# A change to a kernel

A Trainium2 kernel in Tile for eight cores. Each change is traced through the code before it is run; then its result is given, and at the end why.

## The inputs

From the reference program:

~~~python
kernel_name = 'mk_prb_d1_jaxref_r8_49486a'
~~~

The reference program's inputs, by name, type and shape, before any split over the cores:

~~~text
L0_attn_hidden_states: bfloat16 [2, 1024, 512]
L0_attn_up_w: bfloat16 [128, 512]
L0_attn_gate_w: bfloat16 [128, 512]
L0_attn_local_point: bfloat16 [128]
L0_attn_local_approx_output: bfloat16 [512, 128]
L0_attn_fuse_weight: bfloat16 [512, 128, 6]
L0_attn_discount_factor: bfloat16 [6]
L0_attn_ffn_gate_w: bfloat16 [1248, 512]
L0_attn_ffn_up_w: bfloat16 [1248, 512]
L0_attn_ffn_down_w: bfloat16 [512, 1248]
L0_ffn_w_gate: bfloat16 [1376, 512]
L0_ffn_w_up: bfloat16 [1376, 512]
L0_ffn_w_down: bfloat16 [512, 1376]
L0_ffn_s_gate: bfloat16 [1]
L0_ffn_s_up: bfloat16 [1]
L0_ffn_s_down: bfloat16 [1]
~~~

## The kernel

This version passes the check below.

~~~python
import math
from contextlib import ExitStack
import concourse.bass as bass
import concourse.masks as masks
from concourse import mybir
from concourse.libnrt import PhysicalAddress, get_dma_mask_from_physical, logical_to_physical_core_id
AX = ("core_a", "core_b", "hbm")
BF = mybir.dt.bfloat16
F32 = mybir.dt.float32
I16 = mybir.dt.int16
A = mybir.AluOpType
ACTF = mybir.ActivationFunctionType
XAX = mybir.AxisListType.X
ET = mybir.EngineType
H = 512
KT = 4
F1 = 1248
F2 = 1376
CH = 344
S7 = math.sqrt(7.0)
EPS = 1e-5
GROUP = [list(range(8))]
def input_shard_spec():
    return {"L0_attn_hidden_states": (None, AX, None)}
def kernel(tc, ins, outs):
    nc = tc.nc
    out = outs[0]
    x_d = ins["L0_attn_hidden_states"]
    V, S, G, P = nc.vector, nc.scalar, nc.gpsimd, nc.tensor
    def after(later, earlier):
        tc.add_manual_dep(
            later.ins, earlier.ins.name,
            mybir.DependencyInfo(mybir.DependencyClass.Sync, mybir.DependencyReason.DATA),
            reason="order",
        )
    with ExitStack() as es:
        wp = es.enter_context(tc.sbuf_pool(name="wp", bufs=1))
        sp = es.enter_context(tc.sbuf_pool(name="sp", bufs=1))
        rot = es.enter_context(tc.sbuf_pool(name="rot", bufs=3))
        tip = es.enter_context(tc.sbuf_pool(name="tip", bufs=4))
        work = es.enter_context(tc.psum_pool(name="work", bufs=4))
        accp = es.enter_context(tc.psum_pool(name="accp", bufs=2))
        d2p = es.enter_context(tc.psum_pool(name="d2p", bufs=2))
        es.enter_context(tc.manual_schedule(engines={ET.PE, ET.Activation, ET.DVE, ET.SP, ET.Pool}))
        def wt(shape, dt, name):
            return wp.tile(shape, dt, name=name)
        def st(shape, name, dt=F32):
            return sp.tile(shape, dt, name=name)
        SH = F2 * H // 8
        SHF = SH // 128
        xb = wt([128, 2, H], BF, "xb")
        shard = wt([128, 3, SHF], BF, "shard")
        gnat = wt([128, H], BF, "gnat")
        unat = wt([128, H], BF, "unat")
        lnat = wt([128, 4, 128], BF, "lnat")
        fnat = wt([128, 4, 768], BF, "fnat")
        tb = st([128, 2], "tb")
        V.memset(tb[:], 0.0)
        S.activation(tb[:, 1:2], tb[:, 0:1], ACTF.Silu)
        first = nc.sync.dma_start(out=xb[:, 0, :], in_=x_d[0, :, :])
        nc.scalar.dma_start(out=xb[:, 1, :], in_=x_d[1, :, :])
        for arm in tc.SwitchCoreId([ET.Activation], n=128):
            r = int(arm.logical) % 8
            for i, k in enumerate(("L0_ffn_w_gate", "L0_ffn_w_up", "L0_ffn_w_down")):
                nc.scalar.dma_start(
                    out=shard[:, i, :],
                    in_=ins[k][:, :].flatten()[r * SH : (r + 1) * SH].rearrange("(p f) -> p f", p=128),
                )
        after(nc.sync.dma_start(out=gnat[:], in_=ins["L0_attn_gate_w"][:, :]), first)
        nc.sync.dma_start(out=unat[:], in_=ins["L0_attn_up_w"][:, :])
        f_src = ins["L0_attn_fuse_weight"].rearrange("(h p a) s g -> h p a (s g)", h=2, a=2)
        nc.sync.dma_start(out=fnat[:, 0:2, :], in_=f_src[0])
        wz = wt([128, 512], BF, "wz")
        V.memset(wz[:].bitcast(F32), 0.0)
        ones = st([128, 128], "ones")
        V.memset(ones[:], 1.0)
        ident = st([128, 128], "ident", BF)
        masks.make_identity(nc, ident[:])
        mhalf = st([128, 2], "mhalf")
        G.memset(mhalf[:], -0.5)
        ecst = st([128, 6], "ecst")
        G.memset(ecst[:], math.e)
        lp = st([128, 1], "lp", BF)
        disc = st([128, 6], "disc", BF)
        G.dma_start(out=disc[:], in_=ins["L0_attn_discount_factor"][:].partition_broadcast(128))
        G.dma_start(out=lp[:], in_=ins["L0_attn_local_point"].rearrange("(p o) -> p o", o=1))
        ones_b = st([128, 2], "ones_b", BF)
        V.memset(ones_b[:], 1.0)
        def ptile():
            return work.tile([128, KT, 128], BF, name="pt", tag="w")
        gtT = wt([128, KT, 128], BF, "gtT")
        upT = wt([128, KT, 128], BF, "upT")
        def gu_tr(src):
            pt = ptile()
            for k in range(KT):
                P.transpose(pt[:, k, :], src[:, 128 * k : 128 * k + 128], ident[:])
            return pt
        warm = work.tile([128, 512], F32, name="warm", tag="w")
        def warmup(n):
            for _ in range(n):
                P.matmul(warm[:], lhsT=wz[:, 0:128], rhs=wz[:], start=True, stop=True)
        warmup(8)
        P.matmul(warm[:, 0:160], lhsT=wz[:, 0:128], rhs=wz[:, 0:160], start=True, stop=True)
        allp = st([128, 8, 6], "allp")
        with tc.collective(replica_groups=GROUP, shared_outs=[allp[:]], sems=1) as cc:
            stt = st([128, 2, 6], "stt")
            mv = st([128, 2, 2], "mv")
            ve = st([128, 2], "ve")
            rstd = st([128, 2], "rstd")
            rm = st([128, 6], "rm")
            cm = st([128, 6], "cm")
            lpf = st([128, 1], "lpf")
            junk = wt([128, H], BF, "junk")
            part = st([128, 6], "part")
            G.memset(part[:], 0.0)
            junk2 = wt([128, SHF], BF, "junk2")
            absw = wt([128, 2, SHF], BF, "absw")
            pss = d2p.tile([128, 2], F32, name="pss", tag="d2")
            sa = st([128, 2], "sa")
            xn = wt([128, 2, H], BF, "xn")
            def abs_dev(t):
                S.activation(
                    junk[:], xb[:, t, :], ACTF.Abs, scale=-1.0, bias=mv[:, t, 0:1], accum_out=sa[:, t : t + 1]
                )
            def eps_pow(t):
                V.tensor_scalar(ve[:, t : t + 1], mv[:, t, 1:2], EPS, None, A.add)
                G.tensor_tensor(rstd[:, t : t + 1], ve[:, t : t + 1], mhalf[:, t : t + 1], A.pow)
            def abs_act(i, a, b, c):
                S.activation(junk2[:, a:b], shard[:, i, a:b], ACTF.Abs, accum_out=part[:, c : c + 1])
            def abs_pe(i, a, b, c):
                n = b - a
                op = V.tensor_scalar(
                    absw[:, c, 0:n].bitcast(I16), shard[:, i, a:b].bitcast(I16), 0x7FFF, None, A.bitwise_and
                )
                full = list(range(0, n - n % 128, 128))
                for k in full[:1] + [n - n % 128] + full[1:]:
                    m = min(128, n - k)
                    P.matmul(
                        pss[0:m, c : c + 1], lhsT=absw[:, c, k : k + m], rhs=ones_b[:, 0:1],
                        start=k == 0, stop=k == full[-1],
                    )
                return op
            V.bn_stats(out=stt[:, 0, :], in_=xb[:, 0, :])
            V.bn_aggr(out=mv[:, 0, :], in_=stt[:, 0, :])
            V.bn_stats(out=stt[:, 1, :], in_=xb[:, 1, :])
            eps_pow(0)
            V.bn_aggr(out=mv[:, 1, :], in_=stt[:, 1, :])
            V.tensor_scalar(rm[:, 0:1], disc[:, 0:1], -1.0, None, A.mult)
            abs_act(0, 0, SHF, 0)
            abs_pe(1, 0, SHF, 0)
            eps_pow(1)
            abs_act(2, 0, SHF // 2, 4)
            V.tensor_tensor(rm[:, 1:6], disc[:, 0:5], disc[:, 1:6], A.subtract)
            V.tensor_copy(lpf[:], lp[:])
            mid = abs_pe(2, SHF // 2, SHF, 1)
            for t in range(2):
                V.tensor_scalar(
                    xn[:, t, :], xb[:, t, :], mv[:, t, 0:1], rstd[:, t : t + 1], A.subtract, A.mult
                )
            S.copy(part[:, 2:6:3], pss[:])
            after(nc.sync.dma_start(
                out=lnat[:], in_=ins["L0_attn_local_approx_output"].rearrange("(p a) s -> p a s", a=4)
            ), mid)
            nc.sync.dma_start(out=fnat[:, 2:4, :], in_=f_src[1])
            cc.remote_dma_broadcast_einops(allp[:], part[:], remote_sem=cc.sems[0], repeat="R p f -> S p R f")
            cc.wait_inc(cc.sems[0], 16, acquire=[allp[:]])
        G.tensor_tensor(cm[:], ecst[:], rm[:], A.pow)
        sc3 = st([128, 3], "sc3", BF)
        for i, k in enumerate(("L0_ffn_s_gate", "L0_ffn_s_up", "L0_ffn_s_down")):
            G.dma_start(out=sc3[:, i : i + 1], in_=ins[k][:].partition_broadcast(128))
        xnT = wt([128, KT, 256], BF, "xnT")
        fT = {(h, g): wt([128, 2, 256], BF, "fT%d%d" % (h, g)) for h in range(2) for g in (0, 2, 4)}
        laoT = wt([128, H], BF, "laoT")
        fv = fnat[:].rearrange("p a (s g) -> p a g s", g=6)
        def lao_tr():
            pt = ptile()
            for a in range(4):
                P.transpose(pt[:, a, :], lnat[:, a, :], ident[:])
            S.copy(laoT[:].rearrange("s (p a) -> s a p", a=4), pt[:])
        def fuse_tr(h, g):
            pt = ptile()
            for i in range(4):
                P.transpose(pt[:, i, :], fv[:, 2 * h + i % 2, g + i // 2, :], ident[:])
            S.copy(
                fT[h, g][:].rearrange("s g (p a) -> s g a p", a=2),
                pt[:].rearrange("s (g a) p -> s g a p", a=2),
            )
        def xn_tr(t):
            pt = ptile()
            for k in range(KT):
                P.transpose(pt[:, k, :], xn[:, t, 128 * k : 128 * k + 128], ident[:])
            V.tensor_copy(xnT[:, :, 128 * t : 128 * t + 128], pt[:])
        S.copy(gtT[:], gu_tr(gnat)[:])
        xn_tr(0)
        S.copy(upT[:], gu_tr(unat)[:])
        xn_tr(1)
        ga = d2p.tile([128, 256], F32, name="ga", tag="d2")
        ua = work.tile([128, 256], F32, name="ua", tag="w")
        for dst, w in ((ga, gtT), (ua, upT)):
            for t in range(2):
                for k in range(KT):
                    P.matmul(
                        dst[:, 128 * t : 128 * t + 128], lhsT=w[:, k, :], rhs=xnT[:, k, 128 * t : 128 * t + 128],
                        start=k == 0, stop=k == KT - 1,
                    )
        beta = st([128, 2], "beta")
        qsx = st([128, 2], "qsx")
        tot = st([128, 3], "tot")
        dl = wt([128, 256], F32, "dl")
        abs_dev(0)
        abs_dev(1)
        V.tensor_scalar(dl[:], ga[:], lpf[:], None, A.subtract)
        V.scalar_tensor_tensor(beta[:], sa[:], 1.0 / H, rstd[:], A.mult, A.mult)
        V.tensor_scalar(qsx[:], beta[:], EPS, None, A.add)
        V.reciprocal(qsx[:], qsx[:])
        f1g = wt([128, KT, F1], BF, "f1g")
        f1u = wt([128, KT, F1], BF, "f1u")
        f1d = wt([128, 10, H], BF, "f1d")
        f2g = wt([128, KT, F2], BF, "f2g")
        f2u = wt([128, KT, F2], BF, "f2u")
        f2d = wt([128, 11, H], BF, "f2d")
        qb = wt([128, 2, 1408], BF, "qb")
        qT = wt([128, 2, 11, 128], BF, "qT")
        T = nc.sync.dma_start_transpose
        for a, b in ((0, 688), (688, 1376)):
            for w, k in ((f2g, "L0_ffn_w_gate"), (f2u, "L0_ffn_w_up")):
                T(out=w[:, :, a:b], in_=ins[k][a:b, :])
        T(out=f1g[:], in_=ins["L0_attn_ffn_gate_w"][:, :])
        T(out=f1u[:], in_=ins["L0_attn_ffn_up_w"][:, :])
        T(out=f1d[:, 0:5, :], in_=ins["L0_attn_ffn_down_w"][:, 0:640])
        dk = wt([128, 256], F32, "dk")
        tm = wt([128, 7, 256], BF, "tm")
        xqi = wt([128, 2, H], I16, "xqi")
        xq = wt([128, 2, H], BF, "xq")
        xqT = wt([128, KT, 256], BF, "xqT")
        wm = st([128, 3], "wm")
        rs = st([128, 3], "rs")
        gcuc = st([128, 2, 2], "gcuc")
        gc, uc = gcuc[:, 0, :], gcuc[:, 1, :]
        auc = st([128, 2], "auc")
        def power(m):
            V.scalar_tensor_tensor(
                tm[:, m + 1, :], tm[:, m, :], cm[:, m : m + 1], (dk if m == 4 else dl)[:], A.mult, A.mult
            )
        S.copy(tm[:, 0, :], ua[:])
        keep = wt([128, 256], F32, "keep")
        S.activation(keep[:], dl[:], ACTF.Abs)
        power(0)
        nb = st([128, 1], "nb")
        V.scalar_tensor_tensor(qsx[:], qsx[:], S7, rstd[:], A.mult, A.mult)
        G.tensor_scalar(xqi[:, 0, :], xb[:, 0, :], mv[:, 0, 0:1], qsx[:, 0:1], A.subtract, A.mult)
        V.scalar_tensor_tensor(nb[:], mv[:, 1, 0:1], -1.0, qsx[:, 1:2], A.mult, A.mult)
        power(1)
        power(2)
        V.scalar_tensor_tensor(dk[:], keep[:], 2.5, dl[:], A.is_le, A.mult)
        fuse_tr(0, 0)
        fuse_tr(0, 2)
        fuse_tr(0, 4)
        lao_tr()
        acc = [[p.tile([128, 256], F32, name="acc%d" % t, tag=tag) for p, tag in ((accp, "acc"), (d2p, "d2"))] for t in range(2)]
        def attn(g, h):
            w = laoT[:, 256 * h : 256 * h + 256] if g == 0 else fT[h, (g - 1) & ~1][:, (g - 1) & 1, :]
            for t in range(2):
                P.matmul(acc[t][h][:], lhsT=tm[:, g, 128 * t : 128 * t + 128], rhs=w, start=g == 1, stop=g == 6)
        fuse_tr(1, 0)
        attn(1, 0)
        attn(0, 0)
        psw = work.tile([128, 48], F32, name="psw", tag="w")
        P.matmul(psw[:], lhsT=ones[:], rhs=allp[:].rearrange("p r c -> p (r c)"), start=True, stop=True)
        V.tensor_reduce(tot[:], psw[:].rearrange("p (r c q) -> p c r q", c=3, q=2), mybir.AxisListType.XY, A.add)
        V.tensor_scalar(wm[:], tot[:], 1.0 / (F2 * H), None, A.mult)
        power(3)
        V.tensor_scalar(rs[:], wm[:], EPS, None, A.add)
        power(4)
        V.reciprocal(rs[:], rs[:])
        V.tensor_scalar(xq[:, 0, :], xqi[:, 0, :], -8.0, 7.0, A.max, A.min)
        G.tensor_tensor(wm[:], wm[:], sc3[:], A.mult)
        G.tensor_scalar(gc, beta[:], wm[:, 0:1], None, A.mult)
        G.tensor_scalar(uc, beta[:], wm[:, 1:2], None, A.mult)
        def ternA(w, i, act=False):
            n = w.shape[1] * w.shape[2]
            tmp = tip.tile([128, 1536], I16, name="ti")
            tv = tmp[:, 0:n].rearrange("p (a b) -> p a b", a=w.shape[1])
            if act:
                S.activation(tv, w, ACTF.Copy, scale=rs[:, i : i + 1])
            else:
                V.tensor_scalar(tv, w, rs[:, i : i + 1], None, A.mult)
            return tv
        def ternB(w, tv):
            V.tensor_scalar(w, tv, -1.0, 1.0, A.max, A.min)
        def tern2(w, i, c, act=(False, False)):
            ws = [w[:, :, CH * j : CH * j + CH] for j in (c, c + 1)]
            tv = [ternA(x, i, y) for x, y in zip(ws, act)]
            for x, y in zip(ws, tv):
                ternB(x, y)
        s2 = wt([128, 2, F2], F32, "s2")
        def f2mm(w, c, t):
            ps = work.tile([128, 512], F32, name="ps2", tag="w")
            for k in range(KT):
                P.matmul(
                    ps[:, 0:CH], lhsT=xqT[:, k, 128 * t : 128 * t + 128], rhs=w[:, k, CH * c : CH * c + CH],
                    start=k == 0, stop=k == KT - 1,
                )
            return ps
        def xq_tr(t):
            pt = ptile()
            for k in range(KT):
                P.transpose(pt[:, k, :], xq[:, t, 128 * k : 128 * k + 128], ident[:])
            S.copy(xqT[:, :, 128 * t : 128 * t + 128], pt[:])
        fuse_tr(1, 2)
        attn(2, 0)
        attn(3, 0)
        fuse_tr(1, 4)
        S.activation(xqi[:, 1, :], xb[:, 1, :], ACTF.Identity, scale=qsx[:, 1:2], bias=nb[:])
        attn(1, 1)
        attn(0, 1)
        attn(2, 1)
        attn(4, 0)
        attn(3, 1)
        attn(4, 1)
        xq_tr(0)
        attn(5, 0)
        attn(5, 1)
        rr = {}
        def gate_relu(c):
            for t in range(2):
                ps = f2mm(f2g, c, t)
                rr[c, t] = rot.tile([128, CH], F32, name="r2", bufs=6)
                S.activation(rr[c, t][:], ps[:, 0:CH], ACTF.Relu, scale=gc[:, t : t + 1])
        def gate_sq(c, pool=False):
            for t in range(2):
                dst, r = s2[:, t, CH * c : CH * c + CH], rr[c, t]
                if pool:
                    G.tensor_tensor(dst, r[:], r[:], A.mult)
                else:
                    S.activation(dst, r[:], ACTF.Square)
        G.memset(qb[:, :, 640:672], 0.0)
        oscl = st([128, 2], "oscl")
        mx = st([128, 2, 3], "mx")
        gam = st([128, 2], "gam")
        qs = st([128, 2], "qs")
        def up(c):
            cs = slice(CH * c, CH * c + CH)
            for t in range(2):
                ps = f2mm(f2u, c, t)
                V.tensor_tensor(s2[:, t, cs], ps[:, 0:CH], s2[:, t, cs], A.mult)
        def absmax(c0, c1, i):
            V.tensor_reduce(
                mx[:, :, i], s2[:, :, CH * c0 : CH * c1], XAX, A.max, apply_absolute_value=True
            )
        g0, g1 = f2g[:, :, 0:CH], f2g[:, :, CH : 2 * CH]
        ti0 = ternA(g0, 0)
        power(5)
        ternB(g0, ti0)
        V.tensor_scalar(xq[:, 1, :], xqi[:, 1, :], -8.0, 7.0, A.max, A.min)
        ti1 = ternA(g1, 0)
        xq_tr(1)
        attn(6, 0)
        attn(6, 1)
        ternB(g1, ti1)
        gate_relu(0)
        gate_sq(0, pool=True)
        tern2(f2u, 1, 0)
        gate_relu(1)
        gate_sq(1)
        tern2(f2g, 0, 2)
        up(0)
        up(1)
        tern2(f2u, 1, 2, act=(True, False))
        absmax(0, 2, 0)
        gate_relu(2)
        gate_relu(3)
        gate_sq(2)
        gate_sq(3, pool=True)
        V.scalar_tensor_tensor(auc[:], uc, -1.0, uc, A.mult, A.max)
        up(2)
        absmax(2, 3, 1)
        up(3)
        absmax(3, 4, 2)
        V.tensor_reduce(gam[:], mx[:], XAX, A.max)
        V.tensor_tensor(gam[:], gam[:], auc[:], A.mult)
        V.tensor_scalar(qs[:], gam[:], EPS, None, A.add)
        V.reciprocal(qs[:], qs[:])
        V.scalar_tensor_tensor(qs[:], qs[:], 127.0, uc, A.mult, A.mult)
        V.tensor_scalar(oscl[:], gam[:], wm[:, 2:3], 1.0 / 127.0, A.mult, A.mult)
        qi = [rot.tile([128, F2], I16, name="qi") for t in range(2)]
        def quantA(t, a, b):
            V.tensor_scalar(qi[t][:, a:b], s2[:, t, a:b], qs[:, t : t + 1], None, A.mult)
        def quantB(t):
            V.tensor_scalar(qb[:, t, 0:640], qi[t][:, 0:640], -128.0, 127.0, A.max, A.min)
            V.tensor_scalar(qb[:, t, 672:1408], qi[t][:, 640:F2], -128.0, 127.0, A.max, A.min)
        accs = [wt([128, H], F32, "accs%d" % t) for t in range(2)]
        h1 = wt([128, 10, 256], BF, "h1")
        def f2tern(a, b, act=False):
            return f2d[:, a:b, :], ternA(f2d[:, a:b, :], 2, act=act)
        def f1mm(w, i):
            ps = work.tile([128, 2, 256], F32, name="ps1", tag="w")
            for j in range(2):
                a = 128 * (2 * i + j)
                a = a if 2 * i + j < 5 else a - 32
                for k in range(KT):
                    P.matmul(ps[:, j, :], lhsT=w[:, k, a : a + 128], rhs=xnT[:, k, :], start=k == 0, stop=k == KT - 1)
            return ps
        sg = []
        for i in range(5):
            ps = f1mm(f1g, i)
            sg.append(rot.tile([128, 2, 256], F32, name="sg", bufs=5))
            S.activation(sg[i][:], ps[:], ACTF.Silu)
            if i == 1:
                S.activation(qi[1][:, 0:688], s2[:, 1, 0:688], ACTF.Copy, scale=qs[:, 1:2])
        quantA(0, 0, F2)
        quantB(0)
        quantA(1, 688, F2)
        quantB(1)
        T(out=f2d[:, 0:5, :], in_=ins["L0_ffn_w_down"][:, 0:640])
        T(out=qT[:, 0, :, :], in_=qb[:, 0, :])
        T(out=f2d[:, 5:11, :], in_=ins["L0_ffn_w_down"][:, 608:F2])
        T(out=f1d[:, 5:10, :], in_=ins["L0_attn_ffn_down_w"][:, 608:F1])
        T(out=qT[:, 1, :, :], in_=qb[:, 1, :])
        for i in range(5):
            ps = f1mm(f1u, i)
            V.tensor_tensor(h1[:, 2 * i : 2 * i + 2, :], ps[:], sg[i][:], A.mult)
            if i == 2:
                V.memset(h1[0:32, 5, :], 0.0)
                q0, q1 = f2tern(0, 2, True), f2tern(2, 5)
                ternB(*q1)
                ternB(*q0)
            if i < 2:
                for h in range(2):
                    S.copy(accs[i][:, 256 * h : 256 * h + 256], acc[i][h][:])
                G.tensor_tensor(accs[i][:], accs[i][:], xb[:, i, :], A.add)
        pieces = [(0, 0, 256), (0, 256, 512), (1, 0, 256), (1, 256, 512)]
        ev = []
        for i, (t, lo, hi) in enumerate(pieces):
            e = wt([128, 8, hi - lo], BF, "ev%d" % i)
            G.memset(e[:, 1:8, :].bitcast(F32), 0.0)
            ev.append(e)
        fin = []
        def f1down(i, j0, j1):
            t, lo, hi = pieces[i]
            if j0 == 0:
                fin.append(work.tile([128, hi - lo], F32, name="fin%d" % i, tag="w"))
            for j in range(j0, j1):
                P.matmul(
                    fin[i][:], lhsT=h1[:, j, 128 * t : 128 * t + 128], rhs=f1d[:, j, lo:hi],
                    start=j == 0, stop=j == 9,
                )
        def ffn2down(dst, t, lo, hi, j0=0, j1=11):
            for j in range(j0, j1):
                P.matmul(dst, lhsT=qT[:, t, j, :], rhs=f2d[:, j, lo:hi], start=j == 0, stop=j == 10)
        with tc.collective(replica_groups=GROUP, shared_outs=[e[:, 1:8, :] for e in ev], sems=len(pieces)) as cc:
            def send(i, own):
                e, sem = ev[i], cc.sems[i]
                t, lo, hi = pieces[i]
                for arm in tc.SwitchCoreId([ET.Pool, ET.SP], n=128):
                    lg = int(arm.logical)
                    r = lg % 8
                    mine = arm.pa.phys
                    def phys(rank):
                        return logical_to_physical_core_id(lg - r + rank, arm.node_id_4, trn_type="TRN2")
                    if r != 0:
                        pa = PhysicalAddress.from_phys(phys(0), node_id=arm.node_id_4)
                        cc.remote_dma(
                            e[:, r, :], e[:, 0, :], remote_sem=sem, pid=pa.pnc, routing_id=pa.rid,
                            dma_engine_mask=get_dma_mask_from_physical(mine, phys(0)),
                        )
                    else:
                        for k in own:
                            ot, a, b = pieces[k]
                            nc.sync.dma_start(out=out[ot, 0:128, a:b], in_=ev[k][:, 0, :])
                        if i == 0:
                            cc.wait_entry_barrier(synchronizes=[x[:, 1:8, :] for x in ev])
                        n = sum(bin(get_dma_mask_from_physical(phys(k), mine)).count("1") for k in range(1, 8))
                        cc.wait_inc(sem, n, acquire=[e[:, 1:8, :]])
                        nc.sync.dma_start(
                            out=out[t, 128:1024, lo:hi].rearrange("(r p) f -> p r f", p=128), in_=e[:, 1:8, :]
                        )
            def combine(src, t, lo, hi):
                V.scalar_tensor_tensor(
                    accs[t][:, lo:hi], src, oscl[:, t : t + 1], accs[t][:, lo:hi], A.mult, A.add
                )
            def add(dst, i):
                t, lo, hi = pieces[i]
                V.tensor_tensor(dst, fin[i][:], accs[t][:, lo:hi], A.add)
            for i in range(4):
                f1down(i, 0, 5)
            dh = [d2p.tile([128, 256], F32, name="dh%d" % i, tag="d2") for i in range(2)]
            for i in range(2):
                ffn2down(dh[i][:], *pieces[i], 0, 5)
            q1 = f2tern(7, 9, True)
            ternB(*f2tern(5, 7))
            q2 = f2tern(9, 11)
            ternB(*q1)
            ternB(*q2)
            for j in (5, 7, 9):
                for i in range(2):
                    ffn2down(dh[i][:], *pieces[i], j, j + 2)
            for i in range(2):
                combine(dh[i][:], *pieces[i])
            for i in range(2):
                f1down(i, 5, 10)
                add(ev[i][:, 0, :], i)
            send(0, (0, 1))
            for i in range(2, 4):
                t, lo, hi = pieces[i]
                f1down(i, 5, 10)
                add(accs[t][:, lo:hi], i)
            dh.append(accp.tile([128, 256], F32, name="dh2", tag="acc"))
            dh += [p.tile([128, 128], F32, name="dh3", tag=tag) for p, tag in ((d2p, "d2"), (accp, "acc"))]
            for d, i, a, b in ((dh[2], 2, 0, 256), (dh[3], 3, 0, 128), (dh[4], 3, 128, 256)):
                t, base, _ = pieces[i]
                cs = slice(base + a, base + b)
                ffn2down(d[:], t, cs.start, cs.stop)
                V.scalar_tensor_tensor(
                    ev[i][:, 0, a:b], d[:], oscl[:, t : t + 1], accs[t][:, cs], A.mult, A.add
                )
                if a == 0 and b < 256:
                    continue
                send(i - 1, (i,))
            send(3, ())
~~~

## The check

Each version is built for the chip and then run in the instruction-level simulator with its race detector on. The run must end, and the outputs must be finite and agree with the reference within bounds. A version can fail by a data race, a semaphore race, a deadlock, NaN or inf, wrong values, a read of memory that it has not written, or a refusal by the build. The simulator fills memory that was never written with NaN and refuses most reads of bytes that still belong to an earlier tile. Tile gives a tile its slot at its first write; tiles of one tag take their slots in the order in which the code first writes them, while other ready work may be reordered; a deadlock over slots is found when the kernel is built.

## Change 1, to the kernel above

~~~diff
--- before.py
+++ after.py
@@ -133,7 +133,7 @@
                     absw[:, c, 0:n].bitcast(I16), shard[:, i, a:b].bitcast(I16), 0x7FFF, None, A.bitwise_and
                 )
                 full = list(range(0, n - n % 128, 128))
-                for k in full[:1] + [n - n % 128] + full[1:]:
+                for k in full[:1] + [n - n % 128] * (n % 128 > 0) + full[1:]:
                     m = min(128, n - k)
                     P.matmul(
                         pss[0:m, c : c + 1], lhsT=absw[:, c, k : k + m], rhs=ones_b[:, 0:1],
@@ -142,6 +142,7 @@
                 return op
             V.bn_stats(out=stt[:, 0, :], in_=xb[:, 0, :])
             V.bn_aggr(out=mv[:, 0, :], in_=stt[:, 0, :])
+            abs_dev(0)
             V.bn_stats(out=stt[:, 1, :], in_=xb[:, 1, :])
             eps_pow(0)
             V.bn_aggr(out=mv[:, 1, :], in_=stt[:, 1, :])
@@ -149,10 +150,10 @@
             abs_act(0, 0, SHF, 0)
             abs_pe(1, 0, SHF, 0)
             eps_pow(1)
-            abs_act(2, 0, SHF // 2, 4)
+            abs_act(2, 0, SHF - 384, 4)
             V.tensor_tensor(rm[:, 1:6], disc[:, 0:5], disc[:, 1:6], A.subtract)
             V.tensor_copy(lpf[:], lp[:])
-            mid = abs_pe(2, SHF // 2, SHF, 1)
+            mid = abs_pe(2, SHF - 384, SHF, 1)
             for t in range(2):
                 V.tensor_scalar(
                     xn[:, t, :], xb[:, t, :], mv[:, t, 0:1], rstd[:, t : t + 1], A.subtract, A.mult
@@ -172,19 +173,20 @@
         fT = {(h, g): wt([128, 2, 256], BF, "fT%d%d" % (h, g)) for h in range(2) for g in (0, 2, 4)}
         laoT = wt([128, H], BF, "laoT")
         fv = fnat[:].rearrange("p a (s g) -> p a g s", g=6)
-        def lao_tr():
-            pt = ptile()
+        def lao_tr(pt):
             for a in range(4):
                 P.transpose(pt[:, a, :], lnat[:, a, :], ident[:])
-            S.copy(laoT[:].rearrange("s (p a) -> s a p", a=4), pt[:])
-        def fuse_tr(h, g):
-            pt = ptile()
+            S.copy(laoT[:].rearrange("s (p a) -> s a p", a=4), pt)
+        def fuse_tr(h, g, pt):
             for i in range(4):
                 P.transpose(pt[:, i, :], fv[:, 2 * h + i % 2, g + i // 2, :], ident[:])
             S.copy(
                 fT[h, g][:].rearrange("s g (p a) -> s g a p", a=2),
-                pt[:].rearrange("s (g a) p -> s g a p", a=2),
+                pt.rearrange("s (g a) p -> s g a p", a=2),
             )
+        def pair():
+            pt = work.tile([128, 2, KT, 128], BF, name="pt2", tag="w")
+            return pt[:, 0, :, :], pt[:, 1, :, :]
         def xn_tr(t):
             pt = ptile()
             for k in range(KT):
@@ -192,8 +194,9 @@
             V.tensor_copy(xnT[:, :, 128 * t : 128 * t + 128], pt[:])
         S.copy(gtT[:], gu_tr(gnat)[:])
         xn_tr(0)
+        xn_tr(1)
         S.copy(upT[:], gu_tr(unat)[:])
-        xn_tr(1)
+        abs_dev(1)
         ga = d2p.tile([128, 256], F32, name="ga", tag="d2")
         ua = work.tile([128, 256], F32, name="ua", tag="w")
         for dst, w in ((ga, gtT), (ua, upT)):
@@ -207,12 +210,8 @@
         qsx = st([128, 2], "qsx")
         tot = st([128, 3], "tot")
         dl = wt([128, 256], F32, "dl")
-        abs_dev(0)
-        abs_dev(1)
-        V.tensor_scalar(dl[:], ga[:], lpf[:], None, A.subtract)
-        V.scalar_tensor_tensor(beta[:], sa[:], 1.0 / H, rstd[:], A.mult, A.mult)
-        V.tensor_scalar(qsx[:], beta[:], EPS, None, A.add)
-        V.reciprocal(qsx[:], qsx[:])
+        psw = work.tile([128, 48], F32, name="psw", tag="w")
+        P.matmul(psw[:], lhsT=ones[:], rhs=allp[:].rearrange("p r c -> p (r c)"), start=True, stop=True)
         f1g = wt([128, KT, F1], BF, "f1g")
         f1u = wt([128, KT, F1], BF, "f1u")
         f1d = wt([128, 10, H], BF, "f1d")
@@ -228,6 +227,10 @@
         T(out=f1g[:], in_=ins["L0_attn_ffn_gate_w"][:, :])
         T(out=f1u[:], in_=ins["L0_attn_ffn_up_w"][:, :])
         T(out=f1d[:, 0:5, :], in_=ins["L0_attn_ffn_down_w"][:, 0:640])
+        beta = st([128, 2], "beta")
+        qsx = st([128, 2], "qsx")
+        tot = st([128, 3], "tot")
+        dl = wt([128, 256], F32, "dl")
         dk = wt([128, 256], F32, "dk")
         tm = wt([128, 7, 256], BF, "tm")
         xqi = wt([128, 2, H], I16, "xqi")
@@ -242,38 +245,52 @@
             V.scalar_tensor_tensor(
                 tm[:, m + 1, :], tm[:, m, :], cm[:, m : m + 1], (dk if m == 4 else dl)[:], A.mult, A.mult
             )
-        S.copy(tm[:, 0, :], ua[:])
-        keep = wt([128, 256], F32, "keep")
-        S.activation(keep[:], dl[:], ACTF.Abs)
-        power(0)
-        nb = st([128, 1], "nb")
-        V.scalar_tensor_tensor(qsx[:], qsx[:], S7, rstd[:], A.mult, A.mult)
-        G.tensor_scalar(xqi[:, 0, :], xb[:, 0, :], mv[:, 0, 0:1], qsx[:, 0:1], A.subtract, A.mult)
-        V.scalar_tensor_tensor(nb[:], mv[:, 1, 0:1], -1.0, qsx[:, 1:2], A.mult, A.mult)
-        power(1)
-        power(2)
-        V.scalar_tensor_tensor(dk[:], keep[:], 2.5, dl[:], A.is_le, A.mult)
-        fuse_tr(0, 0)
-        fuse_tr(0, 2)
-        fuse_tr(0, 4)
-        lao_tr()
         acc = [[p.tile([128, 256], F32, name="acc%d" % t, tag=tag) for p, tag in ((accp, "acc"), (d2p, "d2"))] for t in range(2)]
         def attn(g, h):
             w = laoT[:, 256 * h : 256 * h + 256] if g == 0 else fT[h, (g - 1) & ~1][:, (g - 1) & 1, :]
             for t in range(2):
                 P.matmul(acc[t][h][:], lhsT=tm[:, g, 128 * t : 128 * t + 128], rhs=w, start=g == 1, stop=g == 6)
-        fuse_tr(1, 0)
+        keep = wt([128, 256], F32, "keep")
+        V.tensor_scalar(dl[:], ga[:], lpf[:], None, A.subtract)
+        V.tensor_reduce(tot[:], psw[:].rearrange("p (r c q) -> p c r q", c=3, q=2), mybir.AxisListType.XY, A.add)
+        V.scalar_tensor_tensor(beta[:], sa[:], 1.0 / H, rstd[:], A.mult, A.mult)
+        V.tensor_scalar(wm[:], tot[:], 1.0 / (F2 * H), None, A.mult)
+        V.tensor_scalar(qsx[:], beta[:], EPS, None, A.add)
+        V.tensor_scalar(rs[:], wm[:], EPS, None, A.add)
+        V.reciprocal(qsx[:], qsx[:])
+        V.reciprocal(rs[:], rs[:])
+        V.scalar_tensor_tensor(qsx[:], qsx[:], S7, rstd[:], A.mult, A.mult)
+        power(0)
+        G.tensor_scalar(xqi[:, 0, :], xb[:, 0, :], mv[:, 0, 0:1], qsx[:, 0:1], A.subtract, A.mult)
+        S.copy(tm[:, 0, :], ua[:])
+        p0, p1 = pair()
+        fuse_tr(0, 0, p0)
+        S.activation(keep[:], dl[:], ACTF.Abs)
+        fuse_tr(0, 2, p1)
+        p0, p1 = pair()
+        fuse_tr(0, 4, p0)
+        lao_tr(p1)
+        power(1)
+        V.tensor_scalar(xqi[:, 1, :], xb[:, 1, :], mv[:, 1, 0:1], qsx[:, 1:2], A.subtract, A.mult)
+        power(2)
+        V.scalar_tensor_tensor(dk[:], keep[:], 2.5, dl[:], A.is_le, A.mult)
+        power(3)
+        V.tensor_scalar(xq[:, 1, :], xqi[:, 1, :], -8.0, 7.0, A.max, A.min)
+        power(4)
+        V.tensor_scalar(xq[:, 0, :], xqi[:, 0, :], -8.0, 7.0, A.max, A.min)
         attn(1, 0)
+        p0, p1 = pair()
+        fuse_tr(1, 0, p0)
+        attn(2, 0)
+        fuse_tr(1, 2, p1)
+        attn(3, 0)
+        p0, p1 = pair()
+        fuse_tr(1, 4, p0)
         attn(0, 0)
-        psw = work.tile([128, 48], F32, name="psw", tag="w")
-        P.matmul(psw[:], lhsT=ones[:], rhs=allp[:].rearrange("p r c -> p (r c)"), start=True, stop=True)
-        V.tensor_reduce(tot[:], psw[:].rearrange("p (r c q) -> p c r q", c=3, q=2), mybir.AxisListType.XY, A.add)
-        V.tensor_scalar(wm[:], tot[:], 1.0 / (F2 * H), None, A.mult)
-        power(3)
-        V.tensor_scalar(rs[:], wm[:], EPS, None, A.add)
-        power(4)
-        V.reciprocal(rs[:], rs[:])
-        V.tensor_scalar(xq[:, 0, :], xqi[:, 0, :], -8.0, 7.0, A.max, A.min)
+        attn(0, 1)
+        attn(1, 1)
+        attn(4, 0)
+        attn(2, 1)
         G.tensor_tensor(wm[:], wm[:], sc3[:], A.mult)
         G.tensor_scalar(gc, beta[:], wm[:, 0:1], None, A.mult)
         G.tensor_scalar(uc, beta[:], wm[:, 1:2], None, A.mult)
@@ -307,19 +324,11 @@
             for k in range(KT):
                 P.transpose(pt[:, k, :], xq[:, t, 128 * k : 128 * k + 128], ident[:])
             S.copy(xqT[:, :, 128 * t : 128 * t + 128], pt[:])
-        fuse_tr(1, 2)
-        attn(2, 0)
-        attn(3, 0)
-        fuse_tr(1, 4)
-        S.activation(xqi[:, 1, :], xb[:, 1, :], ACTF.Identity, scale=qsx[:, 1:2], bias=nb[:])
-        attn(1, 1)
-        attn(0, 1)
-        attn(2, 1)
-        attn(4, 0)
         attn(3, 1)
         attn(4, 1)
+        xq_tr(1)
+        attn(5, 0)
         xq_tr(0)
-        attn(5, 0)
         attn(5, 1)
         rr = {}
         def gate_relu(c):
@@ -352,9 +361,7 @@
         ti0 = ternA(g0, 0)
         power(5)
         ternB(g0, ti0)
-        V.tensor_scalar(xq[:, 1, :], xqi[:, 1, :], -8.0, 7.0, A.max, A.min)
         ti1 = ternA(g1, 0)
-        xq_tr(1)
         attn(6, 0)
         attn(6, 1)
         ternB(g1, ti1)
~~~

### Trace

1. The hunks, in order.
 - `abs_pe`: the remainder chunk is listed only if `n % 128 > 0`. Touches `pss` (tag "d2") and `absw`.
 - `abs_dev(0)` moves to just after the first `bn_aggr`. Touches `junk`, `sa`, `mv`.
 - The split of shard 2 moves from `SHF // 2` to `SHF - 384`. Touches `part` columns 4 and 5, `absw[:, 1]`, `pss` column 1.
 - `lao_tr` and `fuse_tr` take a half from the new `pair()`, a "w" tile of `[128, 2, KT, 128]` BF.
 - `xn_tr(1)` goes before the `upT` copy, and `abs_dev(1)` after it.
 - `psw` and its matmul move up to right after `ua`; the statistics instructions are removed there.
 - `beta`, `qsx`, `tot`, `dl` are allocated a second time.
 - The vector block is rewritten: new places for `power(0..4)`, `S.copy(tm[:, 0, :], ua[:])`, both `xqi` halves and the `attn` calls; `nb` goes away.
 - The `attn` and `xq_tr` calls are reordered later on, and `xq[:, 1]` is clamped earlier.

2. Chunk list. `SHF` = 1376·512/8/128 = 688. For shard 1, n = 688 and n % 128 = 48, so `full` = [0, 128, 256, 384, 512] and the list is [0, 640, 128, 256, 384, 512]. `start` falls on 0 and `stop` on 512, as before. For shard 2, n = 384 and the remainder is 0, so the list is [0, 128, 256]. Without the new factor, k = 384 would have had m = 0. `start` is on 0 and `stop` on 256. Column 1's start clears the bits of the whole bank, but column 0 is complete by then, and bits, not data, are cleared. `abs_act(2, 0, 304, 4)` covers 0..304 and `abs_pe` covers 304..688, so the union is exact. `pss[:, 0:2]` goes to `part[:, 2:6:3]`, columns 2 and 5. Closed.

3. `abs_dev(0)` early: it reads `mv[:, 0, 0:1]`, written by the `bn_aggr` line directly above it, and `xb[:, 0, :]`, already loaded. `junk` and `sa` are allocated earlier in the same block. Does Activation wait on something that waits on it? `bn_aggr` needs only `stt`, which DVE writes by itself. Closed. `abs_dev(1)` comes after the collective, long after the second `bn_aggr`.

4. Second allocations: the first `beta`, `qsx`, `tot`, `dl` tiles share tags with the second ones under `bufs=1`. A slot is taken at first write, and no line writes the first set: every use comes after the names are rebound. No wait arises from them.

5. `pair()` size: 2·4·128·2 bytes = 2048 bytes, one bank. Tag "w" has four slots, and its tiles come in the order `warm`, gate `pt`, `xn_tr(0)`, `xn_tr(1)`, up `pt`, `ua`, `psw`, first pair, second pair, third pair, fourth pair. The third and fourth pairs can take the slot of `ua`, evacuated by `S.copy(tm[:, 0, :], ua[:])`, which stands earlier on the Activation queue. They can also take that of `psw`, read by the `tensor_reduce` into `tot`, which stands earlier on DVE. The halves of one pair are copied and written in one bank by two engines, which the dependency tracking serialises. No slot cycle shows.

6. `psw` early: the matmul reads `allp` after `cc.wait_inc(cc.sems[0], 16, acquire=[allp[:]])`. `wm` and `rs` then come from `tot` in the right order, and `wm` is multiplied by `sc3` only after `rs` read it. Closed.

7. `tm`. The new order is:
 `V.reciprocal(rs[:], rs[:])`
 `V.scalar_tensor_tensor(qsx[:], ...)`
 `power(0)`
 `G.tensor_scalar(xqi[:, 0, :], ...)`
 `S.copy(tm[:, 0, :], ua[:])`.
 `power(0)` emits `V.scalar_tensor_tensor(tm[:, 1, :], tm[:, 0, :], cm[:, 0:1], dl[:], ...)`. Who wrote `tm[:, 0, :]` before? `tm = wt([128, 7, 256], BF, "tm")` allocates only. Between that line and `power(0)` the instructions write `dl`, `tot`, `beta`, `wm`, `qsx` and `rs`, and none writes `tm`. In the old code the copy from `ua` stood ahead of `power(0)`; now it stands behind it.

8. Could the dependency tracking put the copy first anyway? Dependencies follow the order in which the code traces instructions: a read followed by a write of the same bytes is a write-after-read, so `S.copy` must wait for `power(0)`. All five engines are also under `manual_schedule`. The order is thus fixed the wrong way round: `power(0)` reads 256 columns of bf16 in every partition that nothing has written. `tm` is a one-buffer tile under its own name, so it inherits no value meant for it. The read is certain on every schedule, and `tm[:, 1]` through `tm[:, 6]` would all be derived from it.

9. The other `power` calls: `power(1)` to `power(3)` each read what their predecessor wrote. `power(4)` uses `dk`, written from `keep` by the `is_le` line ahead of `power(3)`; `keep` is written by `S.activation(keep[:], dl[:], ACTF.Abs)`, ahead of that. These are in order. The new `V.tensor_scalar(xqi[:, 1, :], ...)` has `mv` and the final `qsx` ahead of it, and is clamped after it; `nb` has no reader left. `xq_tr(1)` and `xq_tr(0)` follow both clamps.

10. `attn` order. The flags are `start=g == 1, stop=g == 6`. For h = 0, `attn(1, 0)` comes first, then 2, 3, 0, 4, 5, 6. For h = 1, the new lines are `attn(0, 1)` and then `attn(1, 1)`. The old order was `attn(1, 1)`, `attn(0, 1)`. So the g = 0 matmul into `acc[t][1]` runs without start, into a bank that `pss` or `ga` used, and the g = 1 matmul then runs with start. The Trainium skill's PSUM page states that a `first_mm` matmul clears the written bits and overwrites its output. The `laoT` contribution to columns 256..511 is lost. That is a second real fault, but it comes later.
 The weights each call needs are otherwise present: `attn(1, 1)` and `attn(2, 1)` use `fT[1, 0]`, `attn(3, 1)` uses `fT[1, 2]`, and `attn(5, 1)` uses `fT[1, 4]`, all copied earlier.

11. Weighing. Step 7 is met first: DVE reaches `power(0)` before PE can run `attn(1, 0)`, which needs `tm[:, 1]`. The fault of step 10 is equally certain but lies downstream. Since unwritten memory is NaN in the simulator, the symptom of step 7 could also be named as NaN, but its cause is a read of bytes never written, met at the read itself. The forecast is a failure by an uninitialised read of `tm[:, 0, :]`.

Verdict before the run: it reads memory that it has not written, or goes out of bounds (chance of passing: 2 in 100).

### Result

The version read memory that it had not written, or went out of bounds.

~~~text
concourse.bass_interp.WorkerFailure: Worker process crashed during simulation: 1 (exit code 1), 2 (exit code 1), 3 (exit code 1), 4 (exit code 1), 5 (exit code 1), 6 (exit code 1), 7 (exit code 1)
Worker 1 raised RuntimeError: Attempt to read data for sbuf tensor tm_680 (id: 59) accessed memory that's uninitialized
(The other workers' errors are in this exception's `raised`, and on stderr.)
~~~

## Trying a fix

Steps 7 and 8 found this: `tm_680` in worker 1's message is `tm`, whose column block 0 `power(0)` reads ahead of `S.copy(tm[:, 0, :], ua[:])`. The copy must come first. Step 10's slip, `attn(0, 1)` before the starting `attn(1, 1)`, is mended too.

~~~diff
--- before.py
+++ after.py
@@ -261,7 +261,7 @@
         V.reciprocal(rs[:], rs[:])
         V.scalar_tensor_tensor(qsx[:], qsx[:], S7, rstd[:], A.mult, A.mult)
+        S.copy(tm[:, 0, :], ua[:])
         power(0)
         G.tensor_scalar(xqi[:, 0, :], xb[:, 0, :], mv[:, 0, 0:1], qsx[:, 0:1], A.subtract, A.mult)
-        S.copy(tm[:, 0, :], ua[:])
         p0, p1 = pair()
         fuse_tr(0, 0, p0)
@@ -288,6 +288,6 @@
         fuse_tr(1, 4, p0)
         attn(0, 0)
+        attn(1, 1)
         attn(0, 1)
-        attn(1, 1)
         attn(4, 0)
         attn(2, 1)
~~~

`power(0)` now depends on the copy, which needs only `ua`, so no cycle arises, and the Activation queue order is unchanged. `attn(1, 1)` opens both second-half groups before `attn(0, 1)` adds to them, and its weights `fT[1, 0]` and `tm[:, 1]` are ready earlier. The remaining risk is a fault hidden behind the early stop, such as the paired banks, the doubled names or the rounding of `xqi[:, 1]`; each looks sound in the code. Chance of passing: 90 in 100.

The patched version passed the check.

The run passed, so `tm` is written before it is read and the outputs agree; the patched version was not run on a chip. The patch cures both faults and keeps the pairs, the early `psw` and the rest of the change. It gives up only the two faulty orders. Moving `power(0)` below the copy would mend the first fault as well. Neither hunk was run alone; the need for the first rests on the code and the message, that for the second on the code.

## Why change 1 failed

`power(0)`'s read of `tm[:, 0, :]` needs a write of its bytes earlier in traced order, because dependencies follow that order; this rests on the code and the message. Before the change the copy of `ua` stood ahead of `power(0)`, which therefore waited for it. A chip would be harmed too: by the code, DVE would multiply whatever SBUF held there, and `power(1)` onward, hence the attention sums, would carry it.

The trace in hindsight. The forecast for change 1 was right, and steps 7 and 8 reached the real cause. The message agrees with step 8 that tracking does not put the copy first.

Step 10's fault was never run by itself: the failing run stopped before showing its effect, and the patched version has the `start` matmul first again. The code and the Trainium skill's PSUM page, by which a `first_mm` matmul overwrites its output, support the lost `laoT` term.

Step 5's "No slot cycle shows" is borne out, since both versions built and the patched version keeps the pairs. Step 2's 688, 640, 304 and 384 recount correctly, and the passing run agrees with its account of the chunks.

To carry over. When instructions are reordered in the code, under a manual schedule or not, check for each moved read or write that the writer of what is read still stands earlier in the code than the read, and for each reordered accumulation group that the `start` matmul still comes first.
